# A change to a kernel

A Trainium2 kernel in raw Bass. Each change is traced through the code before it is run; then its result is given, and at the end why.

## The inputs

The reference program's inputs, by name, type and shape:

~~~text
L0_attn_x: float32 [8, 512, 256]
L0_attn_wq: float32 [256, 256]
L0_attn_wk: float32 [256, 256]
L0_attn_wv: float32 [256, 256]
L0_attn_wo: float32 [256, 256]
L0_ffn_router_w: float32 [64, 256]
L0_ffn_w_gate: float32 [64, 256, 192]
L0_ffn_w_up: float32 [64, 256, 192]
L0_ffn_w_down: float32 [64, 192, 256]
L0_ffn_ws_gate_up: float32 [256, 384]
L0_ffn_ws_down: float32 [192, 256]
L1_attn_Wq: float32 [512, 256]
L1_attn_Wkv_down: float32 [64, 256]
L1_attn_Wk_up: float32 [512, 64]
L1_attn_Wv_up: float32 [512, 64]
L1_attn_Wo: float32 [256, 512]
L1_ffn_Wq: float32 [256, 512]
L1_ffn_Wk: float32 [256, 512]
L1_ffn_Ws: float32 [256, 40]
L1_ffn_Wd: float32 [256, 40]
L1_ffn_Wv: float32 [5, 256, 64]
L1_ffn_Wo: float32 [5, 64, 256]
~~~

## The kernel

This version passes the check below. Parts that the changes do not touch are left out, as marked.

~~~python
import math
from contextlib import ExitStack
import numpy as np
import concourse.bass as bass
from concourse import mybir
F32 = mybir.dt.float32
F32R = mybir.dt.float32r
BF16 = mybir.dt.bfloat16
I32 = mybir.dt.int32
U32 = mybir.dt.uint32
ALU = mybir.AluOpType
ACT = mybir.ActivationFunctionType
# ... lines 13 to 17 left out
DC = D // P
# ... lines 19 to 35 left out
SV = SE * DH1
# ... lines 37 to 86 left out
TO_DVE = [
    (0, "early", "take_group", 2, "before"), (0, "early", "stats", 0, "after"), (0, "late", "shared", 0, "before2"),
# ... lines 89 to 148 left out
def stage_one(nc, sems, sb, ps, dram, cst, TIDF, w, slot_list):
    x_b, xn_b, pw_b, acc_b, acc_2, table = dram
# ... lines 151 to 154 left out
    XT = sb("XT", [P, DC, N])
# ... lines 156 to 158 left out
    QT = sb("QT", [P, PAIRS, N], F32R)
    KT = sb("KT", [P, PAIRS, N], F32R)
# ... lines 161 to 225 left out
    with block as block:
# ... lines 227 to 451 left out
        def _(dve):
# ... lines 453 to 467 left out
            def stats(v, i, par):
# ... lines 469 to 706 left out
            parts = dict(stats=stats, norm=norm, values=values, norms=norms, clamp_sign=clamp_sign, clamp_apply=clamp_apply,
# ... lines 708 to 781 left out
        def _(pool):
# ... lines 783 to 792 left out
            def scatter(v, c0):
                for c in range(c0, c0 + SCATTERS):
                    pool.indirect_dma_start(table, bass.IndirectOffsetOnAxis(ap=IDX[:, c:c + 1], axis=0),
# ... lines 796 to 880 left out
                pe.wait_ge(sems["xe"], e + 1)
                pe.wait_ge(sems[f"weights_in{e % UN}"], 48 * (e // UN + 1))
                for c in range(DC):
                    ins = pe.matmul(g_ps[e % 2][:, 0:2 * F], XE[e % 2][:, c, :], WG[e % UN][:, c, :],
                                    start=(c == 0), stop=(c == DC - 1))
                ins.then_inc(sems["gu_e"], 1)
            def turn_h(e):
                pe.wait_ge(sems["h_e"], e + 1)
                pe.transpose(h_ps[e % 2][:, 0:P], HS[e % 2][:, 0:P], ident[:])
                pe.transpose(h_ps[e % 2][:, P:2 * P], HS[e % 2][:, F - P:F], ident[:]).then_inc(sems["h_tr"], 1)
            def down(e):
                pe.wait_ge(sems["he"], e + 1)
                if e >= 2:
                    pe.wait_ge(sems["ys"], e - 1)
                pe.matmul(y_ps[e % 2][:, 0:D], HE[e % 2][:, 0, :], WD[e % UN][:, 0, :], start=True, stop=False)
                pe.matmul(y_ps[e % 2][:, 0:D], HE[e % 2][P - FC:P, 1, :], WD[e % UN][P - FC:P, 1, :],
                          start=False, stop=True).then_inc(sems["y"], 1)
            def keep_clock(bank, u, n):
                for _ in range(n):
                    pe.matmul(bank[:, 0:2 * F], ident[:], WG[u][:, 0, :], start=True, stop=True)
            pe.wait_ge(sems["slots_f"], 1)
            pe.transpose(x_ps[1][:, 0:E], SF[:], ident[0:E, 0:E]).then_inc(sems["slots_t"], 1)
            pe.wait_ge(sems["weights_in0"], 48)
            keep_clock(y_ps[1], 0, 4)
            turn_x(0)
            for e in range(E):
                gate_up(e)
                if e + 1 < E:
                    turn_x(e + 1)
                if e > 0:
                    down(e - 1)
                turn_h(e)
            down(E - 1)
            keep_clock(x_ps[0], (E - 1) % UN, 16)
        @block.scalar
        def _(act):
            for e in range(E):
                act.wait_ge(sems["gu_e"], e + 1)
                if e >= 2:
                    act.wait_ge(sems["h_e"], e - 1)
                act.activation(SG[e % 2][:], g_ps[e % 2][:, 0:F], ACT.Silu).then_inc(sems["sg"], 1)
                act.wait_ge(sems["h_tr"], e + 1)
                if e >= 2:
                    act.wait_ge(sems["y"], e - 1)
                act.activation(HE[e % 2][:].rearrange("p a b -> p (a b)"), h_ps[e % 2][:, 0:2 * P], ACT.Copy)\
                   .then_inc(sems["he"], 1)
        @block.vector
        def _(dve):
            def take_x(e):
                dve.wait_ge(sems["x_tr"], e + 1)
                dve.tensor_copy(XE[e % 2][:].rearrange("p a b -> p (a b)"), x_ps[e % 2][:, 0:2 * P])\
                   .then_inc(sems["xe"], 1)
            def weigh(e):
                dve.wait_ge(sems["y"], e + 1)
                if e >= len(YS):
                    dve.wait_ge(sems[f"added{e % ACCS}"], 16 * (e // ACCS - 1))
                dve.tensor_scalar(YS[e % len(YS)][:], y_ps[e % 2][:, 0:D], XG[e % ROWS_RING][:, D + e:D + e + 1], None,
                                  ALU.mult).then_inc(sems["ys"], 1)
            dve.wait_ge(sems["slots_in"], 16)
            dve.tensor_copy(SF[:], SI).then_inc(sems["slots_f"], 1)
            dve.wait_ge(sems["slots_t"], 1)
            dve.tensor_copy(IDS[:], x_ps[1][:, 0:E]).then_inc(sems["idx"], 1)
            take_x(0)
            for e in range(E):
                if e + 1 < E:
                    take_x(e + 1)
                dve.wait_ge(sems["sg"], e + 1)
                if e >= 2:
                    dve.wait_ge(sems["h_tr"], e - 1)
                dve.tensor_tensor(HS[e % 2][:], SG[e % 2][:], g_ps[e % 2][:, F:2 * F], ALU.mult).then_inc(sems["h_e"], 1)
                if e > 0:
                    weigh(e - 1)
            weigh(E - 1)
PAIRS1 = H1 // 2
STEPS = PAIRS1 * NT
HALF = STEPS // 2
RUNS = [(1, 0), (1, 1)] + [r for b in range(B - 2) for r in ((2, b), (1, b + 2))] + [(2, B - 2), (2, B - 1)]
TAIL = len(RUNS)
XN_RING = 4
NOW = 5
# ... lines 961 to 1025 stand in the diff
    def put(r, rows_of, b):
        for at, slot, part, i in rows_of:
            rows[r + at // HALF].append((at % HALF, slot, part, i, b))
    for r, (kind, b) in enumerate(RUNS):
        put(r, HEADS_1 if kind == 1 else HEADS_2 if b < B - 2 else HEADS_2_LAST if b < B - 1 else HEADS_2_TAIL, b)
        if r + 1 == TAIL:
            put(r, OUT_2_LATE, b - 1)
            continue
        after, ab = RUNS[r + 1]
        if after == 1:
            put(r, PREP_1 if r else PREP_1_EARLY, ab)
        else:
            early = RUNS[r - 1] != (1, ab)
            out_1, prep_2 = (OUT_1, PREP_2) if early else (OUT_1_LATE, PREP_2_FIRST) if r == 1 else (OUT_1_LAST, PREP_2_LAST)
            put(r, out_1, ab)
            put(r, prep_2, ab)
            if r + 2 < TAIL and RUNS[r + 2][0] == 1:
                put(r, NORM_1 if early else NORM_1_LATE, RUNS[r + 2][1])
        if kind == 2 and b > 0:
            put(r, OUT_2 if b < B - 2 else OUT_2_LAST, b - 1)
    put(0, PREP_FIRST, 0)
    for b in range(1, XN_RING):
        put(0, table((0, 0, D3, "merge", 0)), b)
    for b in range(XN_RING, B):
# ... lines 1050 to 1056 stand in the diff
ROWS = timetable()
SEMS_3 = ["weights_now", "weights_later", "var1", "normed", "item_d", "item_a", "free_d", "free_a", "s", "peak", "prob",
          "turned_d", "turned_a", "in_d", "in_a", "pv_out", "ot", "rs", "spread_in", "head", "gl", "sig", "wv", "experts_in", "vh", "gadd",
          "x4", "out_st", "wide", "wide_in", "rstd1", "own", "joined"] + [f"{n}{i}" for n in ("x_in", "x_sum") for i in range(XN_RING)]
def stage_three(nc, sems, sb, ps, dram, w, raw, ident, shared):
    x_b, x2_b, out_b = dram
    q1, down1, k1, v1 = (raw[k] for k in ("q1", "down1", "k1", "v1"))
    q1a, o1a = sb("q1a", [P, DC, PAIRS1, 2, R1]), sb("o1a", [P, C1, D])
    o1, q2, k2 = sb("o1s", [P, C1, D]), sb("q2s", [P, DC, H1 * DH1]), sb("k2s", [P, DC, H1 * DH1])
    g2, v2, o2 = sb("g2s", [P, DC, 2 * H1 * SE]), sb("v2s", [P, DC, SV]), sb("o2s", [P, 3, D])
    mhalf = sb("mhalf1", [P, NT])
    X = [sb(f"XS{i}", [P, NT, D]) for i in range(XN_RING)]
    XN = sb("XN1", [P, NT, D])
    XT = sb("XT1", [P, DC, N])
    AT1 = sb("AT1", [P, C1, N])
    AT2 = sb("AT2", [P, 3, N])
    OS2 = sb("OS2", [P, N])
    AH = [sb(f"AH{i}", [P, NT, 2, DH1]) for i in range(2)]
    GO = sb("GO", [P, NT, SV])
    GT = sb("GT", [P, NT, SV])
    XV = sb("XV", [P, NT, SV])
    QT, KT = ([shared[:, first + i] for i in range(2)] for first in (4, 6))
    VN = [sb(f"VN{i}", [P, NT, H1 * DH1]) for i in range(2)]
    VM = [sb(f"VM{i}", [P, NT, DH1]) for i in range(2)]
    PR = [[sb(f"PR{i}{h2}", [P, N]) for h2 in range(2)] for i in range(2)]
    PT = [[shared[:, 2 * i + h2] for h2 in range(2)] for i in range(2)]
    def alias(tile, *dims):
        flat = tile[:].rearrange("p a b -> p (a b)")[:, 0:math.prod(dims)]
        if len(dims) == 3:
            return flat.rearrange("p (a b c) -> p a b c", a=dims[0], b=dims[1])
        return flat.rearrange("p (a b) -> p a b", a=dims[0])
    q1t, kvt = alias(XV, PAIRS1, D), alias(GT, 2, PAIRS1, R1)
    GL_POOL, GL_DVE, GT_DVE = alias(AT1, NT, SV), alias(QT[TAIL % 2], NT, SV), alias(KT[TAIL % 2], NT, SV)
    NM = sb("NM", [P, 2, 2])
    SM = sb("SM", [P, 2, NT, 2])
    RS = sb("RS", [P, 2, NT, 2])
    RB = sb("RB", [P, 2 * NT, DH1])
    RBT = sb("RBT", [P, N])
    GL = sb("GL", [P, NT * 2 * H1, SE])
    CN = sb("CN", [P, NT * 2 * H1, SE])
    CM = sb("CM", [P, SE - 1, NT * 2 * H1, SE - 1])
    SIG = sb("SIG", [P, NT, H1, SE])
    WV = sb("WV", [P, NT, H1, SE])
    MO = [sb(f"MO{i}", [P, NT, H1, SE]) for i in range(2)]
    stat = sb("statl1", [P, NT, 6])
    mv = sb("mvl1", [P, NT, 2])
    var = sb("var1b", [P, NT])
    rstd = sb("rstd1b", [P, NT])
    S = [ps(f"S{i}", [P, 2, N]) for i in range(2)]
    TP = [ps(f"TP{i}", [P, N]) for i in range(2)]
    OT = ps("OT", [P, N])
    BK = ps("BK", [P, N])
    loads_later = [
        (o1[:], w["o1"].rearrange("(c p) n -> p c n", p=P)),
        (q2[:], w["q2"].rearrange("(c p) n -> p c n", p=P)), (k2[:], w["k2"].rearrange("(c p) n -> p c n", p=P)),
        (g2[:], w["g2"].rearrange("(c p) n -> p c n", p=P)), (v2[:], w["v2"].rearrange("(c p) n -> p c n", p=P)),
        (o2[:, 0:2, :], w["o2"][0:2 * P, :].rearrange("(c p) n -> p c n", p=P)),
        (o2[3 * P - SV:P, 2, :], w["o2"][2 * P:SV, :]),
    ]
    READER = dict(
        turn_norm="dd", latent="a", queries1="aaaa", values1="d", absorb_out="aa", product_out1="dddd", gates="d",
        experts="aaaa", queries2="aaaa", keys2="aaaa", turn_out2="ddd", product_out2="dddd",
    )
    FIRST = table((0, 0, 3, "absorb", 0), (0, 0, 3, "stats_first", 0), *[(0, 0, 3, "turn_norm", c) for c in range(DC)],
                  (0, 0, 3, "latent", 0), (0, 0, 3, "queries1", 0))
    def reader(part, i):
        return READER[part][i]
    def set_for(kind, b):
        return RUNS.index((kind, b)) % 2
    def carry(v, parts, r, d, *slots):
        for at, slot, part, i, b in ROWS[r]:
            if at == d and slot in slots and part in parts:
                parts[part](v, i, b)
    def begin(v, parts):
        for at, slot, part, i in FIRST:
            if part in parts:
                parts[part](v, i, 0)
    def twos():
        for r in range(TAIL):
            for d in range(HALF):
# ... lines 1137 to 1142 left out
    with nc.Block() as block:
# ... lines 1144 to 1159 left out
        def _(pe):
# ... lines 1161 to 1173 left out
            def turn_norm(v, c, b):
# ... lines 1175 to 1180 left out
            def by_width(part, weight, x, chunks):
                def run(v, i, b):
                    bank = item(v, "free_" + reader(part, i))
                    if (part, i, b) == ("queries1", 0, 0):
# ... lines 1185 to 1204 left out
            def latent(v, i, b):
# ... lines 1206 to 1210 left out
                taken(v, "latent", i, b)
            def values1(v, i, b):
                bank = item(v, "free_d")
                need(v, "latent", b, 0)
# ... lines 1215 to 1218 left out
                taken(v, "values1", i, b)
            def absorb(v, i, b):
# ... lines 1221 to 1228 left out
                for a, raw_w in enumerate((k1, v1)):
# ... lines 1230 to 1253 left out
            def gates(v, i, b):
# ... lines 1255 to 1261 left out
            def product_out1(v, j, b):
# ... lines 1263 to 1270 left out
            def turn_out2(v, c, b):
# ... lines 1272 to 1281 left out
            def product_out2(v, j, b):
# ... lines 1283 to 1290 left out
            def spread(v, pair, b):
# ... lines 1292 to 1297 left out
            def heads1(v, pair, b):
                v.tally("ot").add(1)
            def set_down(v, pair, b):
                v.tally("ot").add(1)
                v.tally("rs").add(1)
            def heads2(v, pair, b):
# ... lines 1304 to 1309 left out
            def scores(v, r, s):
                kind, b = RUNS[r]
                pair, j = s // NT, s % NT
                if j == 0:
                    need(v, f"queries{kind}", b, pair)
                    need(v, *(("latent", b, 0) if kind == 1 else ("keys2", b, pair)))
# ... lines 1316 to 1322 left out
            def turn(v, r, s):
                for h2, way in enumerate("da"):
# ... lines 1325 to 1330 left out
            def attend(v, r, pair, m, last):
# ... lines 1332 to 1341 left out
                if kind == 1 and pair == 0 and m == 0:
                    need(v, "values1", b, 0)
# ... lines 1344 to 1349 left out
            parts = dict(
                turn_norm=turn_norm, latent=latent, gates=gates, turn_out2=turn_out2, product_out1=product_out1,
                product_out2=product_out2, spread=spread, heads1=heads1, heads2=heads2, set_down=set_down,
                queries1=by_width("queries1", lambda c, i: q1a[:, c, i].rearrange("p a r -> p (a r)"), xt, DC),
                values1=values1, absorb=absorb, absorb_out=absorb_out, queries2=by_width("queries2", columns(q2), xt, DC),
                keys2=by_width("keys2", columns(k2), xt, DC),
                experts=by_token("experts", xt_tile, lambda c: v2[:, c, :], DC, SV, "experts_in"),
# ... lines 1357 to 1382 left out
        def _(act):
# ... lines 1384 to 1401 left out
            def experts(v, j, b):
# ... lines 1403 to 1406 left out
            def sigmoid(v, i, b):
# ... lines 1408 to 1421 left out
            def spread(v, pair, b):
                act.wait_ge(sems["item_a"], v.next("item_a"))
                act.activation(RBT[:], BK[:], ACT.Copy).then_inc(sems["spread_in"], 1)
            parts = dict(
                latent=take("latent", lambda i, b: KT[set_for(1, b)][:, 0, :]),
                queries1=take("queries1", lambda i, b: QT[set_for(1, b)][:, i, :], scale=DH1 ** -0.5),
                absorb=absorb, absorb_out=take("absorb_out", lambda i, b: o1a[:, 2 * i:2 * i + 2, :].rearrange("p c d -> p (c d)")),
                experts=experts, sigmoid=sigmoid,
                queries2=take("queries2", lambda i, b: QT[set_for(2, b)][:, i, :], scale=DH1 ** -0.5),
                keys2=take("keys2", lambda i, b: KT[set_for(2, b)][:, i, :]),
                spread=spread,
# ... lines 1433 to 1450 left out
        def _(dve):
# ... lines 1452 to 1462 left out
            def stats(v, second, b):
# ... lines 1464 to 1489 left out
            def product_out1(v, j, b):
# ... lines 1491 to 1497 left out
            def turn_out2(v, c, b):
                dve.wait_ge(sems["item_d"], v.next("item_d"))
                dve.tensor_copy(AT2[:, c, :], free_bank(c) if b == B - 1 else BK[:]).then_inc(sems["free_d"], 1)
            def gate(v, pair, b):
# ... lines 1502 to 1518 left out
            def product_out2(v, j, b):
# ... lines 1520 to 1526 left out
            def gates(v, i, b):
# ... lines 1528 to 1531 left out
            def choose(v, i, b):
# ... lines 1533 to 1577 left out
            def heads1(v, pair, b):
# ... lines 1579 to 1581 left out
            def set_down(v, pair, b):
                dve.wait_ge(sems["pv_out"], v.next("pv_out"))
                dve.tensor_copy(OS2[:], OT[:]).then_inc(sems["ot"], 1)
            def heads2(v, pair, b):
# ... lines 1586 to 1592 left out
            parts = dict(
                stats=stats, turn_norm=take("turn_norm", lambda c, b: XT[:, c, :]),
                values1=take("values1", lambda i, b: VN[set_for(1, b)][:, :, 0:R1],
                             lambda: BK[:, 0:NT * R1].rearrange("p (j r) -> p j r", j=NT)),
                turn_out2=turn_out2, product_out1=product_out1, product_out2=product_out2,
                gates=gates, choose=choose, heads1=heads1, heads2=heads2, gate=gate, join=join,
                set_down=set_down, stats_first=stats_first,
# ... lines 1600 to 1623 left out
        def _(pool):
            def stats(v, second, b):
# ... lines 1626 to 1636 left out
            def mix_values(v, pair, b):
# ... lines 1638 to 1664 left out
            def gate(v, pair, b):
# ... lines 1666 to 1684 left out
            def merge(v, i, b):
# ... lines 1686 to 1689 left out
            parts = dict(stats=stats, stats_first=stats_first, mix_values=mix_values, gate=gate, merge=merge)
# ... lines 1691 to 1698 left out
def build(nc, x, wqkv_t, wo_t, wr_t, w_gu, w_dn, ws_gu, ws_dn, l1w, out):
    names = sorted(PER_BATCH) + SEMS_2 + SEMS_3 + ["cleared", "merged", "loaded", "made", "slots_seen", "filled", "slots_in", "slots_f", "slots_t", "slots_i"]
    with ExitStack() as top:
# ... lines 1702 to 1706 left out
        acc_2 = nc.dram_tensor("stream2", [T + CAP, D], F32, kind="Internal").ap()
# ... lines 1708 to 1836 left out
~~~

## The check

Each version is built for the chip and then run in the instruction-level simulator with its race detector on. The run must end, and the outputs must be finite and agree with the reference within bounds. A version can fail by a data race, a semaphore race, a deadlock, NaN or inf, wrong values, a read of memory that it has not written, or a refusal by the build. The simulator fills memory that was never written with NaN and refuses most reads of bytes that still belong to an earlier tile.

## Change 1, to the kernel above

~~~diff
--- before.py
+++ after.py
@@ -961,65 +961,69 @@
 def table(*rows):
     return [(HALF * late + two, slot, part, i) for late, two, slot, part, i in rows]
 A, Z, D3, C3 = 1, 2, 3, 4
-OUT_1 = table((0, 0, Z, "product_out1", 0), (0, 0, C3, "product_out1", 1), (0, 1, A, "product_out1", 2),
+OUT_1 = table((0, 0, A, "product_out1", 0), (0, 0, C3, "product_out1", 1), (0, 1, A, "product_out1", 2),
               (0, 1, Z, "product_out1", 3), (0, 1, D3, "stats", 1))
 PREP_2 = table(
-    (0, 2, C3, "turn_norm", 0), (0, 3, Z, "turn_norm", 1), (0, 3, C3, "gates", 0),
-    (0, 4, A, "experts", 0), (0, 4, Z, "experts", 1), (0, 4, C3, "experts", 2), (0, 4, D3, "choose", 0), (0, 4, D3, "choose", 1),
-    (0, 5, Z, "experts", 3), (0, 5, D3, "sigmoid", 0), (0, 5, D3, "choose", 2), (0, 5, D3, "choose", 3), (0, 5, C3, "queries2", 0),
-    (0, 6, A, "keys2", 0), (0, 6, Z, "queries2", 1), (0, 6, D3, "choose", 4), (0, 6, D3, "choose", 5), (0, 6, C3, "keys2", 1),
-    (0, 7, D3, "choose", 6), (0, 7, D3, "mix_values", 0), (0, 7, D3, "mix_values", 1), (0, 7, D3, "mix_values", 2),
-    (0, 7, D3, "mix_values", 3), (0, 7, Z, "queries2", 2), (0, 7, C3, "keys2", 2), (1, 0, A, "queries2", 3), (1, 0, Z, "keys2", 3))
+    (0, 3, A, "turn_norm", 0), (0, 3, C3, "turn_norm", 1), (0, 4, A, "gates", 0),
+    (0, 4, Z, "experts", 0), (0, 4, D3, "choose", 0), (0, 4, D3, "choose", 1), (0, 4, C3, "experts", 1),
+    (0, 5, A, "experts", 2), (0, 5, D3, "sigmoid", 0), (0, 5, D3, "choose", 2), (0, 5, D3, "choose", 3), (0, 5, C3, "experts", 3),
+    (0, 6, A, "queries2", 0), (0, 6, Z, "keys2", 0), (0, 6, D3, "choose", 4), (0, 6, D3, "choose", 5), (0, 6, D3, "choose", 6),
+    (0, 6, D3, "mix_values", 0), (0, 6, D3, "mix_values", 1), (0, 6, C3, "queries2", 1),
+    (0, 7, A, "keys2", 1), (0, 7, D3, "mix_values", 2), (0, 7, D3, "mix_values", 3), (0, 7, C3, "queries2", 2),
+    (1, 0, A, "keys2", 2), (1, 1, A, "queries2", 3), (1, 2, A, "keys2", 3))
 OUT_1_LATE = table((0, 2, A, "product_out1", 0), (0, 2, Z, "product_out1", 1), (0, 2, C3, "product_out1", 2),
                    (0, 3, A, "product_out1", 3), (0, 3, D3, "stats", 1))
 PREP_2_FIRST = table(
-    (0, 4, C3, "turn_norm", 0), (0, 5, Z, "turn_norm", 1), (0, 5, C3, "queries2", 0), (0, 6, A, "keys2", 0), (0, 6, Z, "gates", 0),
-    (0, 6, C3, "experts", 0), (0, 6, D3, "choose", 0), (0, 6, D3, "choose", 1), (0, 7, Z, "experts", 1), (0, 7, C3, "experts", 2),
-    (0, 7, D3, "sigmoid", 0), (0, 7, D3, "choose", 2), (0, 7, D3, "choose", 3), (1, 0, A, "experts", 3), (1, 0, D3, "choose", 4),
-    (1, 0, D3, "choose", 5), (1, 1, D3, "choose", 6), (1, 1, D3, "mix_values", 0), (1, 1, D3, "mix_values", 1),
-    (1, 1, D3, "mix_values", 2), (1, 1, D3, "mix_values", 3), (1, 0, Z, "queries2", 1), (1, 0, C3, "keys2", 1),
-    (1, 1, Z, "queries2", 2), (1, 1, C3, "keys2", 2), (1, 2, A, "queries2", 3), (1, 2, Z, "keys2", 3))
-OUT_1_LAST = table((0, 2, A, "product_out1", 0), (0, 2, Z, "product_out1", 1), (0, 2, Z, "product_out1", 2),
-                   (0, 2, C3, "product_out1", 3), (0, 3, D3, "stats", 1))
+    (0, 5, A, "turn_norm", 0), (0, 5, C3, "turn_norm", 1), (0, 6, A, "gates", 0), (0, 6, Z, "queries2", 0), (0, 6, C3, "keys2", 0),
+    (0, 6, D3, "choose", 0), (0, 6, D3, "choose", 1), (0, 6, D3, "choose", 2), (0, 7, A, "experts", 0), (0, 7, C3, "experts", 1),
+    (0, 7, D3, "sigmoid", 0), (0, 7, D3, "choose", 3), (0, 7, D3, "choose", 4), (1, 0, A, "experts", 2), (1, 0, Z, "experts", 3),
+    (1, 0, D3, "choose", 5), (1, 0, D3, "choose", 6), (1, 0, D3, "mix_values", 0), (1, 0, D3, "mix_values", 1),
+    (1, 0, D3, "mix_values", 2), (1, 0, D3, "mix_values", 3), (1, 0, C3, "queries2", 1), (1, 1, A, "keys2", 1),
+    (1, 1, C3, "queries2", 2), (1, 2, A, "keys2", 2), (1, 2, Z, "queries2", 3), (1, 2, C3, "keys2", 3))
+OUT_1_LAST = table((0, 2, Z, "product_out1", 0), (0, 2, C3, "product_out1", 1), (0, 3, A, "product_out1", 2),
+                   (0, 3, Z, "product_out1", 3), (0, 3, D3, "stats", 1))
 PREP_2_LAST = table(
-    (0, 4, C3, "turn_norm", 0), (0, 5, A, "turn_norm", 1), (0, 5, Z, "gates", 0), (0, 5, C3, "experts", 0),
-    (0, 5, D3, "choose", 0), (0, 5, D3, "choose", 1), (0, 6, Z, "queries2", 0), (0, 6, C3, "keys2", 0), (0, 6, D3, "sigmoid", 0),
-    (0, 6, D3, "choose", 2), (0, 6, D3, "choose", 3), (0, 7, A, "experts", 1), (0, 7, Z, "experts", 2), (0, 7, C3, "experts", 3),
-    (0, 7, D3, "choose", 4), (0, 7, D3, "choose", 5), (1, 0, D3, "choose", 6), (1, 0, D3, "mix_values", 0),
-    (1, 0, Z, "queries2", 1), (1, 0, C3, "keys2", 1), (1, 1, A, "queries2", 2), (1, 1, Z, "keys2", 2), (1, 1, C3, "queries2", 3),
-    (1, 2, Z, "keys2", 3), (1, 2, D3, "mix_values", 1), (1, 4, D3, "mix_values", 2), (1, 5, D3, "mix_values", 3))
-NORM_1 = table((0, 3, D3, "stats", 0))
-NORM_1_LATE = table((0, 5, D3, "stats", 0))
+    (0, 5, Z, "turn_norm", 0), (0, 5, C3, "turn_norm", 1), (0, 6, A, "gates", 0), (0, 6, C3, "queries2", 0),
+    (0, 6, D3, "choose", 0), (0, 6, D3, "choose", 1), (0, 6, D3, "choose", 2), (0, 7, A, "keys2", 0), (0, 7, Z, "experts", 0),
+    (0, 7, D3, "sigmoid", 0), (0, 7, D3, "choose", 3), (0, 7, D3, "choose", 4), (0, 7, C3, "experts", 1),
+    (1, 0, A, "experts", 2), (1, 0, Z, "experts", 3), (1, 0, D3, "choose", 5), (1, 0, D3, "choose", 6), (1, 0, D3, "mix_values", 0),
+    (1, 0, C3, "queries2", 1), (1, 1, A, "keys2", 1), (1, 1, C3, "queries2", 2), (1, 2, A, "keys2", 2), (1, 2, Z, "queries2", 3),
+    (1, 2, C3, "keys2", 3), (1, 2, D3, "mix_values", 1), (1, 4, D3, "mix_values", 2), (1, 5, D3, "mix_values", 3))
+NORM_1 = table((0, 7, D3, "stats", 0))
+NORM_1_LATE = table((0, 6, D3, "stats", 0))
 PREP_1 = table(
-    (0, 3, Z, "turn_norm", 0), (0, 3, C3, "turn_norm", 1), (0, 4, Z, "latent", 0), (0, 4, C3, "queries1", 0),
-    (0, 5, A, "values1", 0), (0, 5, Z, "queries1", 1), (0, 5, C3, "queries1", 2), (0, 6, Z, "queries1", 3))
+    (0, 3, Z, "turn_norm", 0), (0, 3, C3, "turn_norm", 1), (0, 5, A, "latent", 0), (0, 6, A, "queries1", 0),
+    (0, 6, C3, "values1", 0), (0, 7, A, "queries1", 1), (1, 1, C3, "queries1", 2), (1, 2, A, "queries1", 3))
 PREP_1_EARLY = table(
-    (0, 2, Z, "turn_norm", 0), (0, 2, C3, "turn_norm", 1), (0, 3, Z, "latent", 0), (0, 3, C3, "queries1", 0),
-    (0, 4, Z, "queries1", 1), (0, 4, C3, "values1", 0), (0, 5, Z, "queries1", 2), (0, 6, A, "queries1", 3))
+    (0, 2, Z, "turn_norm", 0), (0, 2, C3, "turn_norm", 1), (0, 3, A, "latent", 0), (0, 3, C3, "queries1", 0),
+    (0, 4, C3, "queries1", 1), (0, 5, A, "queries1", 2), (0, 6, A, "queries1", 3), (0, 6, Z, "values1", 0))
 PREP_FIRST = table((0, 0, A, "queries1", 1), (0, 0, Z, "values1", 0), (0, 0, C3, "queries1", 2), (0, 1, A, "queries1", 3),
                    (0, 4, A, "absorb_out", 0), (0, 5, C3, "absorb_out", 1))
-OUT_2 = table((0, 0, C3, "turn_out2", 0), (0, 1, Z, "turn_out2", 1), (0, 1, C3, "turn_out2", 2),
-              (0, 2, A, "product_out2", 0), (0, 2, Z, "product_out2", 1), (0, 2, C3, "product_out2", 2),
-              (0, 3, A, "product_out2", 3))
-OUT_2_LAST = table((0, 0, C3, "turn_out2", 0), (0, 1, Z, "turn_out2", 1), (0, 1, C3, "turn_out2", 2),
-                   (0, 3, A, "product_out2", 0), (0, 3, Z, "product_out2", 1), (0, 3, C3, "product_out2", 2),
-                   (0, 4, Z, "product_out2", 3))
-OUT_2_LATE = table((0, 5, Z, "turn_out2", 0), (0, 5, C3, "turn_out2", 1), (0, 6, Z, "turn_out2", 2),
-                   (0, 6, C3, "product_out2", 0), (0, 7, A, "product_out2", 1), (0, 7, Z, "product_out2", 2),
-                   (0, 7, C3, "product_out2", 3))
+OUT_2 = table((0, 0, Z, "turn_out2", 0), (0, 0, C3, "turn_out2", 1), (0, 1, C3, "turn_out2", 2),
+              (0, 2, C3, "product_out2", 0), (0, 3, A, "product_out2", 1), (0, 4, A, "product_out2", 2),
+              (0, 4, C3, "product_out2", 3))
+OUT_2_LAST = table((0, 0, Z, "turn_out2", 0), (0, 0, C3, "turn_out2", 1), (0, 1, C3, "turn_out2", 2),
+                   (0, 3, C3, "product_out2", 0), (0, 4, A, "product_out2", 1), (0, 4, C3, "product_out2", 2),
+                   (0, 5, A, "product_out2", 3))
+OUT_2_LATE = table((0, 5, C3, "turn_out2", 0), (0, 6, A, "turn_out2", 1), (0, 6, C3, "turn_out2", 2),
+                   (0, 7, A, "product_out2", 0), (0, 7, Z, "product_out2", 1), (0, 7, C3, "product_out2", 2),
+                   (1, 0, 1, "product_out2", 3))
 OUT_2_TAIL = table((0, 4, 3, "join", 0), (0, 4, 3, "turn_out2", 0), (0, 4, 3, "turn_out2", 1), (0, 4, 3, "turn_out2", 2),
                    (0, 4, 4, "product_out2", 0), (0, 4, 4, "product_out2", 1), (0, 4, 4, "product_out2", 2),
                    (0, 4, 4, "product_out2", 3))
-HEADS_1 = table((0, 3, A, "spread", 0), (0, 5, A, "spread", 1), (0, 7, A, "spread", 2), (1, 1, A, "spread", 3),
+HEADS_1 = table((0, 3, Z, "spread", 0), (0, 5, Z, "spread", 1), (0, 7, Z, "spread", 2), (1, 1, Z, "spread", 3),
                 (0, 3, D3, "heads1", 0), (0, 5, D3, "heads1", 1), (0, 7, D3, "heads1", 2), (1, 1, D3, "heads1", 3))
 SET_DOWN = table((0, 3, D3, "set_down", 0), (0, 5, D3, "set_down", 1), (0, 7, D3, "set_down", 2))
 HEADS_2 = SET_DOWN + table(
     (1, 1, D3, "set_down", 3),
-    (0, 4, A, "heads2", 0), (0, 6, A, "heads2", 1), (1, 0, A, "heads2", 2), (1, 2, A, "heads2", 3),
+    (0, 4, Z, "heads2", 0), (0, 6, Z, "heads2", 1), (1, 0, Z, "heads2", 2), (1, 2, Z, "heads2", 3),
     (0, 4, D3, "gate", 0), (0, 6, D3, "gate", 1), (1, 0, D3, "gate", 2), (1, 2, D3, "gate", 3))
-HEADS_2_LAST = HEADS_2[:8] + table((0, 4, D3, "gate", 0), (0, 6, D3, "gate", 1), (1, 1, D3, "gate", 2), (1, 3, D3, "gate", 3))
+HEADS_2_LAST = SET_DOWN + table(
+    (1, 1, D3, "set_down", 3),
+    (0, 4, Z, "heads2", 0), (0, 6, Z, "heads2", 1), (1, 1, Z, "heads2", 2), (1, 3, Z, "heads2", 3),
+    (0, 5, D3, "gate", 0), (0, 6, D3, "gate", 1), (1, 1, D3, "gate", 2), (1, 3, D3, "gate", 3))
 HEADS_2_TAIL = SET_DOWN + table(
-    (1, 3, 2, "set_down", 3), (0, 4, A, "heads2", 0), (0, 6, A, "heads2", 1), (1, 0, 2, "heads2", 2), (1, 4, 2, "heads2", 3),
+    (1, 3, 2, "set_down", 3), (0, 4, Z, "heads2", 0), (0, 6, Z, "heads2", 1), (1, 0, 2, "heads2", 2), (1, 4, 2, "heads2", 3),
     (0, 5, D3, "gate", 0), (0, 6, D3, "gate", 1), (1, 0, 3, "gate", 2), (1, 4, 3, "gate", 3))
 def timetable():
     rows = {r: [] for r in range(TAIL + 2)}
@@ -1050,7 +1054,7 @@
         put(RUNS.index((2, b - XN_RING + 1)), table((0, 7, D3, "merge", 0)), b)
     put(0, table((0, 0, D3, "stats", 0)), 1)
     put(TAIL, OUT_2_TAIL, B - 1)
-    order = {p: n for n, p in enumerate(("product_out2", "set_down", "heads1"))}
+    order = {p: n for n, p in enumerate(("product_out2", "set_down", "heads1", "choose", "stats"))}
     for r in rows:
         rows[r].sort(key=lambda row: (row[0], row[1], order.get(row[2], 9)))
     return rows
~~~

### Trace

1. Hunks, in order.
- `OUT_1`, `OUT_1_LATE`, `OUT_1_LAST`: slots of `product_out1` move (bank `BK`, `item_d`/`free_d`); `OUT_1_LATE` is unchanged.
- `PREP_2`, `PREP_2_FIRST`, `PREP_2_LAST`: `turn_norm` (`XT`), `gates` (`GL`), `experts` (`XV`), `choose`, `sigmoid`, `queries2`/`keys2` (`QT`/`KT`), `mix_values` move.
- `NORM_1` goes from two-step 3 to 7, `NORM_1_LATE` from 5 to 6: `stats` 0, which feeds `XN`.
- `PREP_1`, `PREP_1_EARLY`: `latent`, `queries1`, `values1` move; two `queries1` go into the next row.
- `OUT_2`, `OUT_2_LAST`, `OUT_2_LATE`: `turn_out2` (`AT2`), `product_out2`; one entry becomes `(1, 0, 1, "product_out2", 3)`.
- `HEADS_1`, `HEADS_2*`: `spread` and `heads2` go from A to Z; `HEADS_2_LAST` gets its own list.
- The sort in `timetable`: `order` gains `"choose"` (rank 3) and `"stats"` (rank 4).

2. Numbers. `NT` two-step arithmetic: `HALF` is 8 (the tables use 0 to 7), so a pair takes 2 two-steps. A row is sorted by `(row[0], row[1], order.get(row[2], 9))`; Python's sort is stable, so equal keys keep `put` order. Each engine's `carry` walks that same row and runs the parts it owns.

3. `XT`: could a new `turn_norm` overwrite it under a late reader? `PREP_1` leaves `queries1` 3 at two-step 2 slot A of the next row; that row's `PREP_2` has `turn_norm` 0 at 3 A. `PREP_2` leaves `keys2` 3 at 2 A; the next `PREP_1` turns at 3 Z. `PREP_2_FIRST` leaves `keys2` 3 at 2 C3, followed by 3 Z. On TensorE matmuls start and complete in program order, as the Trainium skill's TensorE page states, and DVE copies only after `item_d` for the later transpose. This closes.

4. `QT`/`KT` timing: does a pair arrive before its scores? In `PREP_2_FIRST`, `keys2` 1 is at (1, 1, A), pair 1 starting at two-step 2; in `PREP_2_LAST`, `keys2` 0 is at (0, 7, A), the next row starting one two-step later. Both are one two-step ahead. How far `scores` leads is in left-out lines, so this stays a residual risk rather than a finding.

5. `OS2`: `HEADS_2_LAST` has `set_down` 2 at (0, 7, D3), `heads2` 2 at (1, 1, Z), `set_down` 3 at (1, 1, D3). Slot 2 precedes slot 3, and DVE's own `heads2` part takes pair 2 before DVE runs `dve.tensor_copy(OS2[:], OT[:])`. The separated gate 0 at (0, 5, D3) does not disturb the `item_d` order, since DVE has `heads2` and `gate` as separate parts. Nothing breaks here.

6. `AT1`: in a kind-1 row with `OUT_1`, `product_out1` 3 at (0, 1, Z) precedes `heads1` 0 at (0, 3, D3). `OUT_1_LAST` stands in a kind-2 row with no new `heads1`. `AT2`: `turn_out2` 2 at (0, 1, C3) precedes `product_out2` 0 at 2 or 3. `OUT_2_LATE` turns at 5 and later, after gate 3 at (1, 3). These are in order.

7. `(1, 0, 1, "product_out2", 3)` lands in `rows[TAIL]`, two-step 0, slot 1. Earlier tail entries use slots 2, 3 and 4. Whether the tail carries slot 1 is in left-out lines; it cannot be decided.

8. The sort, row 0. What shares one key? `put(0, table((0, 0, D3, "merge", 0)), b)` runs for b = 1, 2, 3; afterwards `put(0, table((0, 0, D3, "stats", 0)), 1)`. All have two-step 0 and slot 3. Before: all rank 9, so stable order gives merge 1, merge 2, merge 3, stats of batch 1. After: stats has rank 4, merge still 9, so stats of batch 1 comes first, then merges 1 to 3.

9. Does that matter? GpSimd owns both: `parts = dict(stats=stats, stats_first=stats_first, mix_values=mix_values, gate=gate, merge=merge)`. DVE also owns `stats`. `carry` executes in row order, so the pool stream now has `stats(v, 0, 1)` ahead of `merge(v, 0, 1)`. The bodies are left out, but the names fix much: per-ring `x_in{i}` and `x_sum{i}`, `var1`, `rstd1`, `normed`. The merge turns loaded `X[i]` into the sum; batch 1's statistics need that sum; the pool half of `stats` evidently follows DVE's variance.

10. Walk it. DVE reaches stats of batch 1 and needs `x_sum1`, which the pool's merge 1 produces. The pool is first at its own `stats` for batch 1 and needs DVE's `var1` (or the sum itself). Its queue is in order, so merge 1 behind that wait is never issued. DVE waits for the pool, the pool for DVE. No printed line issues batch 1's merge elsewhere: only this `put` names batch 1, the other loop starting at `range(XN_RING, B)`.

11. Could it instead be a race or wrong values? Only if `stats` of batch 1 did not wait for the sum; a separate `x_sum` per ring slot argues it does, and the passing code needs such a cross-engine wait because DVE reads what the pool's merge makes.

12. Other ties: `NORM_1`'s stats at (0, 7, D3) is put in a kind-1 row, later merges at (0, 7, D3) in kind-2 rows, so they never meet. `choose` before `mix_values` keeps a producer ahead, with `gates` already ahead at A. Row 0 is the only inversion.

13. Weighing: the inversion in row 0 is certain from printed lines and met at the first two-step; the tail slot and the scores lead are only possible faults and come later. The forecast is a hang, batch 1's statistics waiting on a merge queued behind them. What could save it is hidden: the bodies of `stats` and `merge`, or a pool loop that carries merges apart.

Verdict before the run: it deadlocks (chance of passing: 14 in 100).

### Result

The version deadlocked.

~~~text
DeadlockException: Deadlock detected!
simulate(): machine quiescent with 18 timeline(s) still parked — deadlock:
  Core 0: DVE waits for PL, PL waits for DVE.
  The program has branches, so an instruction said to be still to come may never run.
  Core 0: DVE is stuck at I-25576 (EventSemaphore, just before kernel.py:1476): x_sum1 (Sem211) is 0 and must be >= 16. PL I-27887 (DMACopy, kernel.py:1693) would add 16, but comes 7 instructions after I-27879, where PL is stuck; 1 more instruction would add to it.
  Core 0: PL is 
~~~

## Trying a fix

Steps 8 to 10 found it. DVE waits at 1476 for `x_sum1`, 0 of 16; PL's DMACopy at 1693, likely batch 1's `merge`, comes 7 instructions after I-27879. PL's own line is cut. The lengthened `order` did this; `merge` must rank before `stats`.

~~~diff
--- before.py
+++ after.py
@@ -1055,5 +1055,5 @@
     put(0, table((0, 0, D3, "stats", 0)), 1)
     put(TAIL, OUT_2_TAIL, B - 1)
-    order = {p: n for n, p in enumerate(("product_out2", "set_down", "heads1", "choose", "stats"))}
+    order = {p: n for n, p in enumerate(("product_out2", "set_down", "heads1", "choose", "merge", "stats"))}
     for r in rows:
         rows[r].sort(key=lambda row: (row[0], row[1], order.get(row[2], 9)))
~~~

Row 0 again runs merges 1, 2 and 3 before `stats` of batch 1, while `choose` and `stats` still precede `mix_values` at a tie. Later merges at (0, 7, D3) share their key with `set_down` only, which ranks earlier and belongs to another engine, so no count changes. The hang may have hidden a fault at the tail's slot 1 or in the `keys2` lead over `scores`; both rest on left-out lines, but neither looks likely. Chance of passing: 78 in 100.

The patched version passed the check.

The run confirms that batch 1's merge must be issued before `stats`, and that the tail's slot 1 and the `keys2` lead pass this check; no run tested either hunk alone, and the patched version was not run on a chip. The patch cures the fault and gives up only the inversion that caused it: `choose` and `stats` keep their order. The line numbers place 1693 in `merge`: the diff adds four lines above it, so it is line 1689 of the first kernel, the last of `merge`'s left-out body. The printed tables show no second place to mend.

## Why change 1 failed

The rule, which comes from the code: an engine issues its row in order, so a part that waits for another engine's signal must not precede, on its own queue, a DMA that the other engine awaits before it gives that signal. In the first kernel `merge` and `stats` both had rank 9, and Python's stable sort kept their `put` order.

A chip would likely hang too (not run): the pool's queue is in order, so merge 1 behind the blocked wait is never issued.

The trace in hindsight. The forecast was right, and steps 8 to 10 decided it: the tie in row 0, the new rank and the queued merge.

Step 12 is false in "Row 0 is the only inversion". In kind-1 rows with both `PREP_2` and `NORM_1`, `mix_values` 2 and 3 share (0, 7, `D3`) with `NORM_1`'s `stats` 0, which is put after them. Rank 4 against 9 sorts `stats` first, and GpSimd owns both parts. The patched version keeps that inversion, at rank 5 against 9, and passes.

Steps 9 to 11 inferred the waits from semaphore names; the message confirms `x_sum1` and the mutual wait, but not `var1`. The line with PL's own wait is cut, so that it stands in `stats` is inferred from the order of the row; the patch, which changes that order, bears it out. The doubts of steps 4 and 7 rested on left-out lines. The patched version keeps those tables, so neither fails this check.

To carry over. When a change adds a part to the rank list of a stable sort that orders per-engine issue, list every entry sharing its key. Check that no part whose wait needs a later entry on the same queue now sorts ahead of it.
